# A change to a kernel

A Trainium2 kernel in raw Bass. Each change is traced through the code before it is run; then its result is given, and at the end why.

## The kernel

This version passes the check below. Parts that the changes do not touch are left out, as marked.

~~~python
from contextlib import ExitStack
import concourse.bass as bass
from concourse import mybir
ALU = mybir.AluOpType
ACT = mybir.ActivationFunctionType
AX = mybir.AxisListType
F32 = mybir.dt.float32
BF16 = mybir.dt.bfloat16
I32 = mybir.dt.int32
U32 = mybir.dt.uint32
LN_EPS = 1e-5
MASKED = -1e30
def loop_by(unroll, eng, count, step):
    rest = count % unroll
    for n in range(unroll + rest):
        step(n, n % unroll)
    with eng.Fori(1, count // unroll) as i:
        for n in range(rest, rest + unroll):
            step(unroll * i + n, n % unroll)
def fusion_program(nc, x, txt, ln1_g, ln1_b, w_patch, b_patch, ln2_g, ln2_b, cls_token, pos_emb,
                   w_attn, w_proj, gate_w, w1, b1, w2, b2, out):
    B, C, HH, _ = x.shape
    S, E = txt.shape[1:]
    PS = 16
    G = HH // PS
    T = 1 + G * G + S
    R = B * G
    PD = C * PS * PS
    PC = PD // 128
    EC = E // 128
    H, DK = 16, E // 16
    X, _, F = w1.shape
# ... lines 33 to 40 left out
    HG = 4
    NG = H // HG
    sorted_rows = nc.dram_tensor("sorted_rows", [NBLK * SLOT, ROW], F32)
    patch_rows = nc.dram_tensor("patch_rows", [R, G, E], F32)
    out_rows = out.rearrange("b t d -> (b t) d")
    with ExitStack() as ctx:
        def sb(name, shape, dt=F32):
            return ctx.enter_context(nc.sbuf_tensor(name, shape, dt))
        def sem(name):
            return ctx.enter_context(nc.semaphore(name))
# ... lines 51 to 54 left out
        def carver(room):
            taken = [0]
            def carve(width):
                taken[0] += width
                assert taken[0] <= room.shape[1]
                return room[:, taken[0] - width:taken[0]]
            return carve
        carve = carver(experts[:, X - 4:X - 1, :].rearrange("p e n -> p (e n)"))
        px = carve(C * PS * HH).rearrange("p (c n) -> p c n", c=C)[0:R]
        pxn = carve(2 * PD).rearrange("p (s n) -> p s n", s=2)[0:R]
        w_patch_sb = carve(PC * E).rearrange("p (c e) -> p c e", c=PC)
        w_nat = carve(4 * EC * E).rearrange("p (n e) -> p n e", n=4 * EC)
        b1_nat = carve(128)[0:X * FC]
        probs = experts[:, X - 1, 0:2 * H * T].rearrange("p (s h t) -> p s h t", s=2, h=H)[0:T]
        WORK = 7184
        work = sb("work", [128, WORK])
        carve = carver(work[:, :])
        pxT = carve(2 * PC * R).rearrange("p (s c r) -> p s c r", s=2, c=PC)
        pz = carve(2 * E).rearrange("p (s n) -> p s n", s=2)[0:R]
        b_patch_bc = carve(E)[0:R]
        ln2_g_bc = carve(E)[0:R]
        ln2_b_bc = carve(E)[0:R]
        pos_bc = carve(G * E).rearrange("p (w n) -> p w n", w=G)[0:R]
        cls_pos = carve(2 * E).rearrange("p (s n) -> p s n", s=2)[0:1]
        carve = carver(work[:, :])
# ... lines 80 to 87 stand in the diff
        x2 = carve(4 * E).rearrange("p (s n) -> p s n", s=2)[0:T]
        x2T = carve(EC * T).rearrange("p (k t) -> p k t", k=EC)
        carve = carver(work[:, :])
        hid = carve(2 * F).rearrange("p (s n) -> p s n", s=2)
        actT = carve(2 * F).rearrange("p (s c t) -> p s c t", s=2, c=FC)
        blk_out = carve(2 * E).rearrange("p (s n) -> p s n", s=2)
        blkT = carve(2 * E).rearrange("p (s c t) -> p s c t", s=2, c=EC)
        blk_in = carve(RING * ROW).rearrange("p (s n) -> p s n", s=RING)
        attn_w = sb("attn_w", [128, EC * 3 * E + EC * E])
        w_attnT = attn_w[:, 0:EC * 3 * E].rearrange("p (k n) -> p k n", k=EC)
        w_projT = attn_w[:, EC * 3 * E:].rearrange("p (k n) -> p k n", k=EC)
        b2_bc = attn_w[:, 0:X * E].rearrange("p (x e) -> p x e", x=X)
        gate_sb = sb("gate_sb", [128, EC, X])
        b1T = sb("b1T", [128, X * FC])
        ident = sb("ident", [128, 128])
        ident_bf = sb("ident_bf", [T, T], BF16)
# ... lines 104 to 112 stand in the diff
        px_six = sb("px_six", [R, G, C, 6])
        pz_six = sb("pz_six", [R, G, 6])
        pmv = sb("pmv", [R, G, 2])
        prs = sb("prs", [R, G, 2])
        zmv = sb("zmv", [R, G, 2])
        zrs = sb("zrs", [R, G, 2])
        six1 = sb("six1", [T, B, 6])
# ... lines 120 to 124 left out
        smax = sb("smax", [T, 2, H])
        rsum = sb("rsum", [T, H])
        logits = sb("logits", [T, B, X])
# ... lines 128 to 143 left out
        pos = sb("pos", [T, B], I32)
# ... lines 145 to 147 left out
        blk_ex = sb("blk_ex", [1, NBLK], I32)
        empty_row = sb("empty_row", [128, ROW])
        ones_f = sb("ones_f", [T, X])
        bank = [ctx.enter_context(nc.psum_tensor(f"bank{i}", [128, 512], F32)) for i in range(8)]
# ... lines 152 to 157 left out
        ld_tok = sem("ld_tok")
        ld_w = [sem(f"ld_w{e}") for e in range(X)]
        st_patch = [sem("st_patch0"), sem("st_patch1")]
        st_empty = sem("st_empty")
        st_rows = sem("st_rows")
        ld_blk = [sem(f"ld_blk{s}") for s in range(RING)]
        ld_b2 = sem("ld_b2")
# ... lines 165 to 172 stand in the diff
        px_rstd = sem("px_rstd")
        px_norm = sem("px_norm")
        px_T = sem("px_T")
        px_Tcopied = sem("px_Tcopied")
        pz_ps = sem("pz_ps")
        pz_biased = sem("pz_biased")
        pz_stats = sem("pz_stats")
# ... lines 180 to 188 left out
        wT_ps = sem("wT_ps")
        wT_copied = sem("wT_copied")
        ln1_chain = sem("ln1_chain")
        ln1_stats = sem("ln1_stats")
        ln1_pool = sem("ln1_pool")
        xn_scaled = sem("xn_scaled")
        xn_ready = sem("xn_ready")
# ... lines 196 to 202 stand in the diff
        max_done = sem("max_done")
        shifted = sem("shifted")
        exp_done = sem("exp_done")
        pT_ps = sem("pT_ps")
        pT_copied = sem("pT_copied")
        pv_ps = sem("pv_ps")
        rsum_done = sem("rsum_done")
        o_done = sem("o_done")
        oT_ps = sem("oT_ps")
        oT_copied = sem("oT_copied")
        proj_ps = sem("proj_ps")
        resid_done = sem("resid_done")
        ln2_chain = sem("ln2_chain")
        ln2_stats = sem("ln2_stats")
        ln2_pool = sem("ln2_pool")
        x2n_ready = sem("x2n_ready")
        x2_kept = sem("x2_kept")
        x2T_ps = sem("x2T_ps")
        x2T_copied = sem("x2T_copied")
        logit_ps = sem("logit_ps")
        logit_kept = sem("logit_kept")
# ... lines 224 to 231 left out
        blkT_ps = sem("blkT_ps")
        blkT_copied = sem("blkT_copied")
        hid_ps = sem("hid_ps")
        hid_copied = sem("hid_copied")
        hidT_ps = sem("hidT_ps")
        gelu_done = sem("gelu_done")
        y_ps = sem("y_ps")
# ... lines 239 to 262 stand in the diff
        @block.sync
        def _(sp):
            xv = x.rearrange("b c (h p) w -> c b h (p w)", p=PS)
            for c in range(C):
                sp.dma_start(px[:, c, :], xv[c]).then_inc(ld_x[c], 16)
            sp.dma_start(rows[T - S:T, :, RES:RES + E], txt.rearrange("b s e -> s b e")).then_inc(ld_txt, 16)
            sp.wait_ge(cls_done, 1)
            sp.dma_start(rows[0:1, :, RES:RES + E], cls_pos[:, 0:1, :].to_broadcast([1, B, E])).then_inc(ld_txt, 16)
            for w in range(G):
                sp.wait_ge(pz_done, w + 1)
                sp.dma_start(patch_rows[:, w, :], pz[:, w % 2, :]).then_inc(st_patch[w % 2], 16)
            for par in range(2):
                sp.wait_ge(st_patch[par], 8 * G)
            sp.dma_start(rows[1:1 + G * G, :, RES:RES + E],
# ... lines 277 to 281 left out
            sp.wait_ge(pT_ps, NG * B)
# ... lines 283 to 286 left out
            def load_block(k, slot):
                if not early(k, RING):
# ... lines 289 to 293 left out
        def _(pool):
            pool.memset(ident[:, :], 0.0).then_inc(pool_chain, 1)
            pool.memset(ident_bf[:, :], 0.0).then_inc(pool_chain, 1)
            pool.memset(mask_bf[:, :, :], 0.0).then_inc(pool_chain, 1)
            pool.memset(before[:, :], 1.0).then_inc(pool_chain, 1)
            pool.memset(ones_bf[:, :], 1.0).then_inc(pool_const, 1)
            pool.memset(ones_f[:, :], 1.0).then_inc(pool_const, 1)
# ... lines 301 to 307 stand in the diff
                               base=0, pattern=[[-1, T]], channel_multiplier=1).then_inc(pool_const, 1)
            pool.affine_select(out=mask_bf[:, :, :], in_=mask_bf[:, :, :], compare_op=ALU.is_ge, fill=MASKED,
# ... lines 310 to 316 stand in the diff
                      allow_small_or_imprecise_dtypes=True).then_inc(pool_const, 1)
            pool.iota(blk_no[:, :], pattern=[[1, NBLK]], base=0, channel_multiplier=0,
                      allow_small_or_imprecise_dtypes=True).then_inc(pool_const, 1)
            pool.iota(rows[:, :, TOK].bitcast(I32), pattern=[[T, B]], base=0, channel_multiplier=1)\
                .then_inc(pool_const, 1)
            pool.iota(empty_row[:, TOK:TOK + 1].bitcast(I32), pattern=[[0, 1]], base=NOBODY,
                      channel_multiplier=0).then_inc(pool_const, 1)
            pool.memset(rows[:, :, TOK + 1:ROW], 0.0).then_inc(pool_const, 1)
            pool.wait_ge(pool_const, 14)
            for k in range(NBLK):
                pool.dma_start(sorted_rows[k * SLOT:(k + 1) * SLOT, :], empty_row[:, :]).then_inc(st_empty, 16)
            def rstd(mv, rs, chain, base):
                n, m, _ = mv.shape
                pool.tensor_tensor(rs[:, :, 1], mv[:, :, 1], eps[0:n, 0:m], ALU.add).then_inc(chain, 1)
                pool.wait_ge(chain, base + 1)
                pool.tensor_tensor(rs[:, :, 0], rs[:, :, 1], minus_half[0:n, 0:m], ALU.pow).then_inc(chain, 1)
                pool.wait_ge(chain, base + 2)
                return pool.tensor_tensor(rs[:, :, 1], mv[:, :, 0], rs[:, :, 0], ALU.mult)
            pool.wait_ge(ld_patch, PATCH_LOADS)
            for w in range(G):
                ins = pool.tensor_tensor(pos_bc[:, w, :], pos_bc[:, w, :], ln2_b_bc, ALU.add)
            ins.then_inc(posb_done, 1)
            for w in range(G + 2):
                if w < G:
# ... lines 341 to 345 left out
            for par in range(2):
                pool.wait_ge(st_patch[par], 8 * G)
            pool.wait_ge(ld_txt, 32)
            pool.memset(v_aug[:, :, :, :], 1.0).then_inc(v_ones, 1)
            def ln1_rstd(n):
                g = slice(LN1_GROUPS[n].start, LN1_GROUPS[n].stop)
# ... lines 352 to 354 left out
            def normalise(n, par):
                pool.tensor_tensor(xn[:, par, :], rows[:, n, RES:RES + E],
                                   rs1[:, n, 0:1].to_broadcast([T, E]), ALU.mult).then_inc(xn_scaled, 1)
                pool.wait_ge(xn_scaled, n + 1)
                pool.tensor_tensor(xn[:, par, :], xn[:, par, :],
                                   rs1[:, n, 1:2].to_broadcast([T, E]), ALU.subtract).then_inc(xn_ready, 1)
            ln1_rstd(0)
# ... lines 362 to 371 stand in the diff
                    pool.wait_ge(ln2_pool, 4 * b + 3)
                    if not early(b, 2):
                        pool.wait_ge(x2T_ps, b - 1)
                    pool.tensor_tensor(x2[:, par, 0:E], x2[:, par, RES:RES + E],
                                       rs2[:, par, 0:1].to_broadcast([T, E]), ALU.mult).then_inc(ln2_pool, 1)
                    pool.wait_ge(ln2_pool, 4 * b + 4)
                    pool.tensor_tensor(x2[:, par, 0:E], x2[:, par, 0:E],
                                       rs2[:, par, 1:2].to_broadcast([T, E]), ALU.subtract).then_inc(x2n_ready, 1)
                    pool.wait_ge(x2n_ready, b + 1)
                    pool.tensor_copy(rows[:, b, 0:2 * E], x2[:, par, :]).then_inc(x2_kept, 1)
            attention_steps(pool, attention)
            pool.wait_ge(st_empty, 16 * NBLK)
            pool.wait_ge(x2_kept, B)
            pool.wait_ge(resid_done, B)
# ... lines 386 to 404 left out
        def _(act):
# ... lines 406 to 417 left out
            pos_v = pos_emb[0, 1:1 + G * G, :].rearrange("(a h w) e -> a h (w e)", a=1, w=G)
            act.dma_start(pos_bc.rearrange("r w e -> r (w e)"), pos_v.to_broadcast([B, G, G * E]))\
# ... lines 420 to 424 left out
            act.dma_start(gate_sb[:, :, :], gate_w.rearrange("(k p) x -> p k x", p=128)).then_inc(ld_const, 16)
            act.dma_start(b1_nat[:, :], b1.rearrange("x (c p) -> (x c) p", p=128)).then_inc(ld_const, 16)
            act.wait_ge(ld_patch, PATCH_LOADS)
            def patch_evict(w, par):
                act.wait_ge(px_T, w + 1)
                if not early(w, 2):
                    act.wait_ge(pz_ps, w - 1)
                for c in range(PC):
                    src = bank[2 * par + c // 3][:, (c % 3) * R:(c % 3 + 1) * R]
                    ins = act.activation(pxT[:, par, c, :], src, ACT.Identity,
                                         bias=pg[:, 1, c // 2, c % 2:c % 2 + 1],
                                         scale=pg[:, 0, c // 2, c % 2:c % 2 + 1])
                ins.then_inc(px_Tcopied, 1)
            loop_by(2, act, G, patch_evict)
            for n in range(3 * EC + EC):
                act.wait_ge(wT_ps, n + 1)
                dst = w_attnT[:, :, n * 128:(n + 1) * 128] if n < 3 * EC else \
                    w_projT[:, :, (n - 3 * EC) * 128:(n - 3 * EC + 1) * 128]
                act.activation(dst, bank[6][:, 0:EC * 128].rearrange("p (k n) -> p k n", k=EC),
# ... lines 444 to 459 stand in the diff
                        act.wait_ge(pv_ps, b)
# ... lines 461 to 481 stand in the diff
                        act.wait_ge(pv_ps, f - 1)
# ... lines 483 to 505 stand in the diff
            act.wait_ge(blk_ex_done, 1)
            def expert(k, par):
                e = act.value_load(blk_ex[0:1, bass.ds(k, 1)], min_val=0, max_val=X - 1)
                for c in range(FC):
                    if c % 4 == 0:
                        act.wait_ge(hidT_ps, 2 * k + c // 4 + 1)
                        if not early(k, 2):
                            act.wait_ge(y_ps, k - 1)
                    ins = act.activation(actT[:, par, c, :], bank[4 + c // 4][:, c % 4 * 128:(c % 4 + 1) * 128],
# ... lines 515 to 519 left out
        def _(pe):
            pe.wait_ge(pool_const, 7)
            def patch_T(w, par):
                pe.wait_ge(px_norm, w + 1)
                if not early(w, 2):
                    pe.wait_ge(px_Tcopied, w - 1)
                for c in range(PC):
                    ins = pe.transpose(bank[2 * par + c // 3][:, (c % 3) * R:(c % 3 + 1) * R],
                                       pxn[:, par, c * 128:(c + 1) * 128], ident[0:R, 0:R])
                ins.then_inc(px_T, 1)
            def patch_mm(w, par):
                pe.wait_ge(px_Tcopied, w + 1)
                if not early(w, 2):
                    pe.wait_ge(pz_biased, w - 1)
                for c in range(PC):
                    ins = pe.matmul(bank[4 + par][0:R, 0:E], pxT[:, par, c, :], w_patch_sb[:, c, :],
# ... lines 536 to 541 left out
            with pe.Fori(1, G // 2) as i:
# ... lines 543 to 546 left out
            patch_mm(G - 1, 1)
            for n in range(4 * EC):
# ... lines 549 to 551 left out
                    pe.wait_ge(wT_copied, n)
                for k in range(EC):
                    ins = pe.transpose(bank[6][:, k * 128:(k + 1) * 128],
                                       w_nat[:, n, k * 128:(k + 1) * 128], ident[:, :])
                ins.then_inc(wT_ps, 1)
            pe.wait_ge(wT_copied, 4 * EC)
# ... lines 558 to 589 stand in the diff
                                            xnT[:, par, k, :], start=(k == 0), stop=(k == EC - 1))
                    ins.then_inc(qk_ps, 1)
# ... lines 592 to 659 stand in the diff
            pe.matmul(bank[0][0:T, 0:B * X], before[:, :], picks, start=True, stop=False)
            for d in range(1, B):
                ins = pe.matmul(bank[0][0:T, d * X:B * X], ones_bf[:, :], picks[:, 0:(B - d) * X],
                                start=False, stop=(d == B - 1))
            pe.matmul(bank[1][0:T, 0:B * X], ones_bf[:, :], picks, start=True, stop=True).then_inc(rank_ps, 1)
            pe.wait_ge(blk_ex_done, 1)
            for e in range(X):
                pe.wait_ge(ld_w[e], 32)
            def block_T(k, slot):
                pe.wait_ge(ld_blk[slot], 16 // RING * (k - slot) + 16)
                if not early(k, 1):
                    pe.wait_ge(blkT_copied, k)
                for c in range(EC):
                    ins = pe.transpose(bank[6][:, c * 128:(c + 1) * 128],
                                       blk_in[:, slot, c * 128:(c + 1) * 128], ident[:, :])
                ins.then_inc(blkT_ps, 1)
            def hidden(k, par):
                e = pe.value_load(blk_ex[0:1, bass.ds(k, 1)], min_val=0, max_val=X - 1)
                pe.wait_ge(blkT_copied, k + 1)
                if not early(k, 2):
                    pe.wait_ge(hid_copied, 2 * (k - 1))
                for n in range(F // 512):
                    for c in range(EC):
                        ins = pe.matmul(bank[2 * par + n][:, :], blkT[:, par, c, :],
# ... lines 684 to 686 left out
            def hidden_T(k, par):
                for n in range(2):
                    pe.wait_ge(hid_copied, 2 * k + n + 1)
                    if not early(k, 1):
                        pe.wait_ge(gelu_done, 2 * k + n - 1)
                    for c in range(FC // 2):
                        ins = pe.transpose(bank[4 + n][:, c * 128:(c + 1) * 128],
                                           hid[:, par, (4 * n + c) * 128:(4 * n + c + 1) * 128], ident[:, :])
                    ins.then_inc(hidT_ps, 1)
            def down(k, par):
                e = pe.value_load(blk_ex[0:1, bass.ds(k, 1)], min_val=0, max_val=X - 1)
                if not early(k, 1):
                    pe.wait_ge(y_biased, k)
                for c in range(FC):
                    if c % 4 == 0:
                        pe.wait_ge(gelu_done, 2 * k + c // 4 + 1)
                    ins = pe.matmul(bank[7][:, 0:E], actT[:, par, c, :], w2_sb[:, bass.ds(e, 1), c, :],
# ... lines 704 to 712 left out
            block_T(0, 0)
            hidden(0, 0)
            block_T(1, 1)
            loop_by(RING, pe, NBLK - 2, turn)
            turn(NBLK - 2, 0, more=False)
            hidden_T(NBLK - 1, 1)
# ... lines 719 to 729 stand in the diff
            def patch_stats(w):
                for c in range(C):
                    if w == 0:
                        dve.wait_ge(ld_x[c], 16)
                    ins = dve.bn_stats(px_six[:, w, c, :], patches[:, c, w])
                ins.then_inc(p_chain, 1)
                dve.wait_ge(p_chain, w + 1)
                dve.bn_aggr(pmv[:, w, :], px_six[:, w, :, :]).then_inc(px_stats, 1)
            def patch_norm(w):
# ... lines 739 to 741 left out
                dve.tensor_scalar(pxn[:, w % 2, :].rearrange("r (c p q) -> r c p q", c=C, p=PS),
                                  patches[:, :, w], prs[:, w, 0:1], prs[:, w, 1:2],
                                  ALU.mult, ALU.subtract).then_inc(px_norm, 1)
            def proj_stats(w):
# ... lines 746 to 748 left out
                dve.tensor_tensor(pz[:, w % 2, :], bank[4 + w % 2][0:R, 0:E], b_patch_bc, ALU.add)\
                   .then_inc(pz_biased, 1)
                dve.wait_ge(pz_biased, w + 1)
# ... lines 752 to 754 left out
            def proj_norm(w):
                z = pz[:, w % 2, :]
                dve.wait_ge(pz_rstd, w + 1)
                dve.tensor_scalar(z, z, zrs[:, w, 0:1], zrs[:, w, 1:2], ALU.mult, ALU.subtract).then_inc(pz_chain, 1)
                dve.wait_ge(pz_chain, 3 * w + 2)
                dve.tensor_tensor(z, z, ln2_g_bc, ALU.mult).then_inc(pz_chain, 1)
# ... lines 761 to 764 left out
            for w in range(G + 2):
                if w + 1 < G:
                    patch_stats(w + 1)
                if w < G:
# ... lines 769 to 773 left out
            dve.wait_ge(ld_tok, 16)
            for n, entries in enumerate(LN1_GROUPS):
                for b in entries:
                    ins = dve.bn_stats(six1[:, b, :], rows[:, b, RES:RES + E])
                ins.then_inc(ln1_chain, 1)
                dve.wait_ge(ln1_chain, n + 1)
# ... lines 780 to 789 stand in the diff
                    if not early(b, 1):
                        dve.wait_ge(oT_ps, b)
                    dve.tensor_tensor(o_sb.rearrange("p (h d) -> p h d", h=H), ov[:, :, 0:DK],
# ... lines 793 to 809 stand in the diff
                    if not early(b, 2):
                        dve.wait_ge(x2_kept, b - 1)
# ... lines 812 to 824 stand in the diff
            steps = [0]
            def then(ins):
                steps[0] += 1
                ins.then_inc(r_chain, 1)
                dve.wait_ge(r_chain, steps[0])
            over_x = lambda v: v.unsqueeze(2).to_broadcast([T, B, X])
            over_b = lambda v: v.unsqueeze(1).to_broadcast([T, B, X])
            dve.wait_ge(logit_kept, B)
            then(dve.tensor_reduce(lmax[:, :], logits[:, :, :], AX.X, ALU.max))
            dve.tensor_tensor(lexp[:, :, :], logits[:, :, :], over_x(lmax[:, :]), ALU.subtract)\
               .then_inc(l_shifted, 1)
            then(dve.tensor_tensor(lkey[:, :, :], logits[:, :, :], over_x(lmax[:, :]), ALU.is_equal))
            then(dve.scalar_tensor_tensor(out=lkey[:, :, :], in0=lkey[:, :, :], scalar=float(-X),
                                          in1=over_b(expert_no[:, :]), op0=ALU.mult, op1=ALU.add))
            then(dve.tensor_reduce(lfirst[:, :], lkey[:, :, :], AX.X, ALU.min))
            then(dve.tensor_tensor(chosen[:, :, :], lkey[:, :, :], over_x(lfirst[:, :]), ALU.is_equal))
            dve.tensor_copy(chosen_bf[:, :, :], chosen[:, :, :]).then_inc(chosen_done, 1)
            dve.wait_ge(rank_ps, 1)
            then(dve.tensor_reduce(count[:, :], bank[1][0:T, 0:B * X].rearrange("p (b x) -> p x b", b=B),
                                   AX.X, ALU.add))
            then(dve.tensor_tensor(many[:, :, :], count[:, :].unsqueeze(2).to_broadcast([T, X, NFULL]),
                                   filled[:, :].unsqueeze(1).to_broadcast([T, X, NFULL]), ALU.is_gt))
            then(dve.tensor_reduce(nblk[:, :], many[:, :, :], AX.X, ALU.add))
            then(dve.tensor_tensor_scan(blk_end[:, :], ones_f[:, :], nblk[:, :], 0.0, ALU.mult, ALU.add))
            then(dve.tensor_tensor(start[:, :], blk_end[:, :], nblk[:, :], ALU.subtract))
            then(dve.tensor_scalar(start[:, :], start[:, :], float(SLOT), None, ALU.mult))
            then(dve.tensor_tensor(slot_of[:, :, :], bank[0][0:T, 0:B * X].rearrange("p (b x) -> p b x", b=B),
                                   over_b(start[:, :]), ALU.add))
            then(dve.tensor_tensor(slot_of[:, :, :], slot_of[:, :, :], chosen[:, :, :], ALU.mult))
            then(dve.tensor_reduce(pos_f[:, :], slot_of[:, :, :], AX.X, ALU.add))
            dve.tensor_copy(pos[:, :], pos_f[:, :]).then_inc(pos_done, 1)
            dve.wait_ge(l_exp, 1)
            then(dve.tensor_reduce(lsum[:, :], lexp[:, :, :], AX.X, ALU.add))
            dve.reciprocal(rows[:, :, WGT], lsum[:, :]).then_inc(weight_done, 1)
            then(dve.tensor_tensor(blk_cmp[:, :, :], blk_no[:, :].unsqueeze(2).to_broadcast([1, NBLK, X]),
                                   blk_end[0:1, :].unsqueeze(1).to_broadcast([1, NBLK, X]), ALU.is_ge))
            then(dve.tensor_reduce(blk_ex_f[:, :], blk_cmp[:, :, :], AX.X, ALU.add))
            dve.tensor_scalar(blk_ex[:, :], blk_ex_f[:, :], float(X - 1), None, ALU.min).then_inc(blk_ex_done, 1)
            dve.wait_ge(blk_ex_done, 1)
            dve.wait_ge(ld_b2, 16)
            def copy_block(k, par):
                dve.wait_ge(blkT_ps, k + 1)
                if not early(k, 2):
                    dve.wait_ge(hid_ps, 2 * (k - 1))
                dve.tensor_copy(blkT[:, par, :, :], bank[6][:, 0:E].rearrange("p (c t) -> p c t", c=EC))\
                   .then_inc(blkT_copied, 1)
            def copy_hidden(k, par):
                for n in range(2):
                    dve.wait_ge(hid_ps, 2 * k + n + 1)
                    if not early(k, 2):
                        dve.wait_ge(hidT_ps, 2 * (k - 2) + n + 1)
                    dve.tensor_copy(hid[:, par, n * 512:(n + 1) * 512], bank[2 * par + n][:, :])\
                       .then_inc(hid_copied, 1)
            def finish_block(k, slot):
# ... lines 879 to 882 left out
                if not early(k, 2):
                    dve.wait_ge(st_out[par], 8 * (k - par))
                dve.tensor_tensor(y, bank[7][:, 0:E], b2_bc[:, e, :], ALU.add).then_inc(y_biased, 1)
                dve.wait_ge(y_biased, k + 1)
                dve.wait_ge(ld_blk[slot], 16 // RING * (k - slot) + 16)
                dve.scalar_tensor_tensor(out=y, in0=y, scalar=blk_in[:, slot, WGT:WGT + 1],
                                         in1=blk_in[:, slot, RES:RES + E], op0=ALU.mult, op1=ALU.add)\
# ... lines 890 to 923 left out
~~~

## The check

Each version is built for the chip and then run in the instruction-level simulator with its race detector on. The run must end, and the outputs must be finite and agree with the reference within bounds. A version can fail by a data race, a semaphore race, a deadlock, NaN or inf, wrong values, a read of memory that it has not written, or a refusal by the build. The simulator fills memory that was never written with NaN and refuses most reads of bytes that still belong to an earlier tile.

## Change 1, to the kernel above

~~~diff
--- before.py
+++ after.py
@@ -80,8 +80,8 @@
         probsT = carve(H * T).rearrange("p (h t) -> p h t", h=H)[0:T]
         xn = carve(2 * E).rearrange("p (s n) -> p s n", s=2)[0:T]
         xnT = carve(2 * EC * T).rearrange("p (s k t) -> p s k t", s=2, k=EC)
-        qT = carve(2 * EC * T).rearrange("p (s k t) -> p s k t", s=2, k=EC)
-        kT_split = carve(2 * EC * 2 * T).rearrange("p (s k o t) -> p s k o t", s=2, k=EC, o=2)
+        qT = carve(EC * T).rearrange("p (k t) -> p k t", k=EC)
+        k_heads = carve(H * T).rearrange("p (k h t) -> p k h t", k=EC, h=H // EC)
         v_aug = carve(2 * H * (DK + 1)).rearrange("p (s h d) -> p s h d", s=2, h=H)[0:T]
         o_sb = carve(E)[0:T]
         oT = carve(EC * T).rearrange("p (k t) -> p k t", k=EC)
@@ -104,9 +104,7 @@
         mask_bf = sb("mask_bf", [T, HG, T], BF16)
         before = sb("before", [T, T], BF16)
         ones_bf = sb("ones_bf", [T, T], BF16)
-        part_no = sb("part_no", [128, 1], I32)
-        part_bit = sb("part_bit", [128, 1], I32)
-        parity_of = sb("parity_of", [128, 2])
+        head_of = sb("head_of", [128, H // EC])
         minus_half = sb("minus_half", [128, B])
         eps = sb("eps", [128, B])
         pg = sb("pg", [128, 2, C, PC // C])
@@ -165,8 +163,6 @@
         st_out = [sem("st_out0"), sem("st_out1")]
         pool_const = sem("pool_const")
         pool_chain = sem("pool_chain")
-        dve_const = sem("dve_const")
-        dve_chain = sem("dve_chain")
         cls_done = sem("cls_done")
         v_ones = sem("v_ones")
         px_stats = sem("px_stats")
@@ -196,7 +192,8 @@
         xnT_ps = sem("xnT_ps")
         xnT_copied = sem("xnT_copied")
         qk_ps = sem("qk_ps")
-        qk_copied = sem("qk_copied")
+        q_copied = sem("q_copied")
+        k_copied = sem("k_copied")
         v_ps = sem("v_ps")
         v_copied = sem("v_copied")
         scores_ps = sem("scores_ps")
@@ -239,24 +236,17 @@
         y_biased = sem("y_biased")
         blk_done = sem("blk_done")
         LN1_GROUPS = (range(0, 2), range(2, B))
-        def head_at(n):
-            g, j = n // HG, n % HG
-            return H // EC * (j // 2) + 2 * g + j % 2
         PATCH_LOADS = 16 * (PC // C + 2 * (PC // C) + 3 + 1)
         def attention_steps(eng, step):
-            def at(s, par):
-                if isinstance(s, int):
-                    step(s if s < B else None, s - 2 if 0 <= s - 2 < B else None,
-                         s - 3 if 0 <= s - 3 < B else None, par)
-                else:
-                    step(s, s - 2, s - 3, par)
             for s in range(4):
-                at(s, s % 2)
+                step(s, s % 2)
             with eng.Fori(2, B // 2 - 1) as i:
-                at(2 * i, 0)
-                at(2 * i + 1, 1)
+                step(2 * i, 0)
+                step(2 * i + 1, 1)
             for s in range(B - 2, B + 3):
-                at(s, s % 2)
+                step(s, s % 2)
+        def entry(n):
+            return n if not isinstance(n, int) or 0 <= n < B else None
         def early(index, least):
             return isinstance(index, int) and index < least
         block = ctx.enter_context(nc.Block())
@@ -301,7 +291,8 @@
             pool.memset(minus_half[:, :], -0.5)
             pool.memset(eps[:, :], LN_EPS).then_inc(pool_const, 1)
             pool.memset(empty_row[:, :], 0.0).then_inc(pool_chain, 1)
-            pool.wait_ge(pool_chain, 5)
+            pool.memset(head_of[:, :], 1.0).then_inc(pool_chain, 1)
+            pool.wait_ge(pool_chain, 6)
             pool.affine_select(out=ident[:, :], in_=ident[:, :], compare_op=ALU.not_equal, fill=1.0,
                                base=0, pattern=[[-1, 128]], channel_multiplier=1).then_inc(pool_const, 1)
             pool.affine_select(out=ident_bf[:, :], in_=ident_bf[:, :], compare_op=ALU.not_equal, fill=1.0,
@@ -310,7 +301,11 @@
                                base=0, pattern=[[0, HG], [-1, T]], channel_multiplier=1).then_inc(pool_const, 1)
             pool.affine_select(out=before[:, :], in_=before[:, :], compare_op=ALU.is_gt, fill=0.0,
                                base=0, pattern=[[1, T]], channel_multiplier=-1).then_inc(pool_const, 1)
-            pool.iota(part_no[:, :], pattern=[[0, 1]], base=0, channel_multiplier=1).then_inc(pool_const, 1)
+            pool.affine_select(out=head_of[:, :], in_=head_of[:, :], compare_op=ALU.is_ge, fill=0.0,
+                               base=0, pattern=[[-DK, H // EC]], channel_multiplier=1).then_inc(pool_chain, 1)
+            pool.wait_ge(pool_chain, 7)
+            pool.affine_select(out=head_of[:, :], in_=head_of[:, :], compare_op=ALU.is_ge, fill=0.0,
+                               base=DK - 1, pattern=[[DK, H // EC]], channel_multiplier=-1).then_inc(pool_const, 1)
             pool.iota(expert_no[:, :], pattern=[[1, X]], base=0, channel_multiplier=0,
                       allow_small_or_imprecise_dtypes=True).then_inc(pool_const, 1)
             pool.iota(filled[:, :], pattern=[[SLOT, NFULL]], base=0, channel_multiplier=0,
@@ -362,10 +357,11 @@
             normalise(0, 0)
             normalise(1, 1)
             ln1_rstd(1)
-            def attention(f, b, r, par):
-                if f is not None and not early(f, 1) and not (isinstance(f, int) and f + 1 >= B):
-                    pool.wait_ge(xnT_ps, f)
-                    normalise(f + 1, 1 - par)
+            def attention(s, par):
+                ahead, b = entry(s + 2), entry(s - 2)
+                if ahead is not None:
+                    pool.wait_ge(xnT_ps, s + 1)
+                    normalise(ahead, par)
                 if b is not None:
                     pool.wait_ge(ln2_stats, b + 1)
                     rstd(mv2[:, par:par + 1, :], rs2[:, par:par + 1, :], ln2_pool, 4 * b).then_inc(ln2_pool, 1)
@@ -444,16 +440,17 @@
                                ACT.Copy).then_inc(wT_copied, 1)
             act.wait_ge(wT_ps, 4 * EC + 1)
             act.activation(b1T[:, :], bank[6][:, 0:X * FC], ACT.Copy).then_inc(wT_copied, 1)
-            act.wait_ge(dve_const, 1)
             act.wait_ge(v_ones, 1)
-            def attention(f, b, r, par):
+            def copy_xnT(n, par):
+                act.wait_ge(xnT_ps, n + 1)
+                if not early(n, 2):
+                    act.wait_ge(v_ps, n - 1)
+                act.activation(xnT[:, par, :, :], bank[7][:, 0:EC * T].rearrange("p (k t) -> p k t", k=EC),
+                               ACT.Copy).then_inc(xnT_copied, 1)
+            copy_xnT(0, 0)
+            def attention(s, par):
+                n, f, e, b, r = entry(s + 1), entry(s), entry(s - 1), entry(s - 2), entry(s - 3)
                 A, BB = bank[0], bank[1]
-                if f is not None:
-                    act.wait_ge(xnT_ps, f + 1)
-                    if not early(f, 2):
-                        act.wait_ge(v_ps, f - 1)
-                    act.activation(xnT[:, par, :, :], A[:, 0:EC * T].rearrange("p (k t) -> p k t", k=EC),
-                                   ACT.Copy).then_inc(xnT_copied, 1)
                 def copy_pT(g):
                     act.wait_ge(pT_ps, NG * b + g + 1)
                     if g == 0 and not early(b, 1):
@@ -461,21 +458,33 @@
                     act.activation(probsT[:, HG * g:HG * (g + 1), :],
                                    bank[6 + g % 2][0:T, 0:HG * T].rearrange("p (h t) -> p h t", h=HG),
                                    ACT.Copy).then_inc(pT_copied, 1)
+                def exponentiate(g):
+                    act.wait_ge(shifted, NG * e + g + 1)
+                    p = probs[:, 1 - par, HG * g:HG * (g + 1), :]
+                    act.activation(p, p, ACT.Exp, scale=float(DK) ** -0.5).then_inc(exp_done, 1)
                 if b is not None:
                     copy_pT(0)
                     copy_pT(1)
                 if f is not None:
                     act.wait_ge(qk_ps, f + 1)
-                    if not early(f, 2):
-                        act.wait_ge(scores_ps, NG * (f - 1))
-                    qk = A[:, 0:2 * EC * T].rearrange("p (n k t) -> p n k t", n=2, k=EC)
-                    act.activation(qT[:, par, :, :], qk[:, 0], ACT.Copy)
-                    act.activation(kT_split[:, par, :, 0, :], qk[:, 1], ACT.Copy, scale=parity_of[:, 0:1])
-                    act.activation(kT_split[:, par, :, 1, :], qk[:, 1], ACT.Copy, scale=parity_of[:, 1:2])\
-                       .then_inc(qk_copied, 1)
+                    if not early(f, 1):
+                        act.wait_ge(scores_ps, NG * f)
+                    act.activation(qT[:, :, :], A[:, 0:EC * T].rearrange("p (k t) -> p k t", k=EC),
+                                   ACT.Copy).then_inc(q_copied, 1)
                 if b is not None:
                     copy_pT(2)
                     copy_pT(3)
+                if e is not None:
+                    exponentiate(0)
+                    exponentiate(1)
+                if n is not None:
+                    copy_xnT(n, 1 - par)
+                if r is not None:
+                    act.wait_ge(x2T_ps, r + 1)
+                    if not early(r, 1):
+                        act.wait_ge(logit_ps, r)
+                    act.activation(x2T[:, :, :], A[:, 0:EC * T].rearrange("p (k t) -> p k t", k=EC),
+                                   ACT.Copy).then_inc(x2T_copied, 1)
                 if f is not None:
                     act.wait_ge(v_ps, f + 1)
                     if not early(f, 2):
@@ -483,23 +492,16 @@
                     act.activation(v_aug[:, par, :, 0:DK],
                                    BB[0:T, 0:E].rearrange("p (h d) -> p h d", h=H), ACT.Copy)\
                        .then_inc(v_copied, 1)
+                if e is not None:
+                    exponentiate(2)
                 if b is not None:
                     act.wait_ge(oT_ps, b + 1)
                     if not early(b, 1):
                         act.wait_ge(proj_ps, b)
                     act.activation(oT[:, :, :], BB[:, 0:EC * T].rearrange("p (k t) -> p k t", k=EC),
                                    ACT.Copy).then_inc(oT_copied, 1)
-                if r is not None:
-                    act.wait_ge(x2T_ps, r + 1)
-                    if not early(r, 1):
-                        act.wait_ge(logit_ps, r)
-                    act.activation(x2T[:, :, :], A[:, 0:EC * T].rearrange("p (k t) -> p k t", k=EC),
-                                   ACT.Copy).then_inc(x2T_copied, 1)
-                if f is not None:
-                    for g in range(NG):
-                        act.wait_ge(shifted, NG * f + g + 1)
-                        p = probs[:, par, HG * g:HG * (g + 1), :]
-                        act.activation(p, p, ACT.Exp, scale=float(DK) ** -0.5).then_inc(exp_done, 1)
+                if e is not None:
+                    exponentiate(3)
             attention_steps(act, attention)
             act.wait_ge(l_shifted, 1)
             act.activation(lexp[:, :, :], lexp[:, :, :], ACT.Exp).then_inc(l_exp, 1)
@@ -558,32 +560,48 @@
             pe.wait_ge(ld_const, 32)
             pe.transpose(bank[6][:, 0:X * FC], b1_nat[:, :], ident[0:X * FC, 0:X * FC]).then_inc(wT_ps, 1)
             pe.wait_ge(wT_copied, 4 * EC + 1)
-            def attention(f, b, r, par):
+            def norm_T(n, par):
+                pe.wait_ge(xn_ready, n + 1)
+                for k in range(EC):
+                    ins = pe.transpose(bank[7][:, k * T:(k + 1) * T], xn[:, par, k * 128:(k + 1) * 128],
+                                       ident[0:T, 0:T])
+                ins.then_inc(xnT_ps, 1)
+            norm_T(0, 0)
+            pe.wait_ge(px_Tcopied, G)
+            pe.wait_ge(pz_biased, G)
+            def attention(s, par):
+                n, f, b, r = entry(s + 1), entry(s), entry(s - 2), entry(s - 3)
                 A, BB = bank[0], bank[1]
                 def probs_T(g):
                     pe.wait_ge(exp_done, NG * b + g + 1)
-                    if not (early(b, 1) and g < 2):
+                    if g >= 2:
                         pe.wait_ge(pT_copied, NG * b + g - 1)
+                    elif g == 1 and f is not None:
+                        pe.wait_ge(xnT_copied, f + 1)
+                    elif g == 0 and not early(b, 1):
+                        pe.wait_ge(o_done, b)
                     for j in range(HG):
                         ins = pe.transpose(bank[6 + g % 2][0:T, j * T:(j + 1) * T],
                                            probs[:, par, HG * g + j, :], ident[0:T, 0:T])
                     ins.then_inc(pT_ps, 1)
-                if f is not None:
-                    pe.wait_ge(xn_ready, f + 1)
-                    if early(f, 1):
-                        pe.wait_ge(px_Tcopied, G)
-                        pe.wait_ge(pz_biased, G)
-                    if not early(f, 4):
-                        pe.wait_ge(logit_kept, f - 3)
-                    for k in range(EC):
-                        ins = pe.transpose(A[:, k * T:(k + 1) * T], xn[:, par, k * 128:(k + 1) * 128],
-                                           ident[0:T, 0:T])
-                    ins.then_inc(xnT_ps, 1)
+                def weighted_v(g):
+                    for h in range(HG * g, HG * (g + 1)):
+                        ins = pe.matmul(bank[6][0:T, h * (DK + 1):(h + 1) * (DK + 1)], probsT[:, h, :],
+                                        v_aug[:, par, h, :], start=True, stop=True)
+                    if g == NG - 1:
+                        ins.then_inc(pv_ps, 1)
+                def scores(g):
+                    c, h = HG * g // (H // EC), HG * g % (H // EC)
+                    pe.matmul(bank[2 + g][0:T, 0:HG * T], qT[:, c, :],
+                              k_heads[:, c, h:h + HG, :].rearrange("p h t -> p (h t)"),
+                              start=False, stop=True).then_inc(scores_ps, 1)
                 if b is not None:
                     probs_T(0)
                     probs_T(1)
                 if f is not None:
                     pe.wait_ge(xnT_copied, f + 1)
+                    if not early(f, 4):
+                        pe.wait_ge(x2T_copied, f - 3)
                     for m in range(2 * EC):
                         for k in range(EC):
                             ins = pe.matmul(A[:, m * T:(m + 1) * T], w_attnT[:, k, m * 128:(m + 1) * 128],
@@ -592,68 +610,73 @@
                 if b is not None:
                     probs_T(2)
                     probs_T(3)
-                    pe.wait_ge(pT_copied, NG * (b + 1))
-                    pe.wait_ge(v_copied, b + 1)
-                    if f is not None:
-                        pe.wait_ge(qk_copied, f + 1)
-                    else:
-                        pe.wait_ge(logit_kept, b - 1)
-                    for n in range(H):
-                        h = head_at(n)
-                        ins = pe.matmul(A[0:T, h * (DK + 1):(h + 1) * (DK + 1)], probsT[:, n, :],
-                                        v_aug[:, par, h, :], start=True, stop=True)
-                    ins.then_inc(pv_ps, 1)
                 if f is not None:
                     if not early(f, 3):
                         pe.wait_ge(resid_done, f - 2)
+                    if not early(f, 4):
+                        pe.wait_ge(logit_kept, f - 3)
                     for k in range(EC):
                         ins = pe.matmul(BB[0:T, 0:E], xnT[:, par, k, :], w_attnT[:, k, 2 * E:3 * E],
                                         start=(k == 0), stop=(k == EC - 1))
                     ins.then_inc(v_ps, 1)
-                    pe.wait_ge(qk_copied, f + 1)
                     for g in range(NG):
                         if not early(f, 1):
                             pe.wait_ge(shifted, NG * (f - 1) + g + 1)
                         pe.matmul(bank[2 + g][0:T, 0:HG * T], ident_bf[:, :],
                                   mask_bf[:, :, :].rearrange("p h t -> p (h t)"), start=True, stop=False)
-                    for c in range(EC):
-                        for g in range(NG):
-                            ins = pe.matmul(bank[2 + g][0:T, 2 * c * T:2 * (c + 1) * T],
-                                            qT[32 * g:32 * g + 32, par, c, :],
-                                            kT_split[32 * g:32 * g + 32, par, c, :, :].rearrange("p o t -> p (o t)"),
-                                            start=False, stop=(c == EC - 1))
-                            if c == EC - 1:
-                                ins.then_inc(scores_ps, 1)
+                if b is not None:
+                    pe.wait_ge(pT_copied, NG * (b + 1))
+                    pe.wait_ge(v_copied, b + 1)
+                    weighted_v(0)
+                    weighted_v(1)
+                if n is not None:
+                    norm_T(n, 1 - par)
+                if b is not None:
+                    weighted_v(2)
+                    weighted_v(3)
+                if f is not None:
+                    pe.wait_ge(q_copied, f + 1)
+                    pe.wait_ge(k_copied, f + 1)
+                if r is not None:
+                    pe.wait_ge(x2n_ready, r + 1)
+                    if f is None:
+                        pe.wait_ge(x2T_copied, r)
+                    for k in range(EC):
+                        ins = pe.transpose(A[:, k * T:(k + 1) * T], x2[:, 1 - par, k * 128:(k + 1) * 128],
+                                           ident[0:T, 0:T])
+                    ins.then_inc(x2T_ps, 1)
+                if f is not None:
+                    for g in range(NG - 1):
+                        scores(g)
                 if b is not None:
                     pe.wait_ge(o_done, b + 1)
                     if f is not None:
                         pe.wait_ge(v_copied, f + 1)
                     else:
                         pe.wait_ge(resid_done, b)
+                        pe.wait_ge(logit_kept, b - 1)
                     for k in range(EC):
                         ins = pe.transpose(BB[:, k * T:(k + 1) * T], o_sb[:, k * 128:(k + 1) * 128],
                                            ident[0:T, 0:T])
                     ins.then_inc(oT_ps, 1)
+                if f is not None:
+                    scores(NG - 1)
+                if b is not None:
+                    pe.wait_ge(oT_copied, b + 1)
                 if r is not None:
-                    pe.wait_ge(x2n_ready, r + 1)
+                    pe.wait_ge(x2T_copied, r + 1)
                     if b is None:
                         pe.wait_ge(logit_kept, r)
+                        pe.wait_ge(resid_done, B)
                     for k in range(EC):
-                        ins = pe.transpose(A[:, k * T:(k + 1) * T], x2[:, 1 - par, k * 128:(k + 1) * 128],
-                                           ident[0:T, 0:T])
-                    ins.then_inc(x2T_ps, 1)
-                if b is not None:
-                    pe.wait_ge(oT_copied, b + 1)
+                        ins = pe.matmul(BB[0:T, E:E + X], x2T[:, k, :], gate_sb[:, k, :],
+                                        start=(k == 0), stop=(k == EC - 1))
+                    ins.then_inc(logit_ps, 1)
+                if b is not None:
                     for k in range(EC):
                         ins = pe.matmul(BB[0:T, 0:E], oT[:, k, :], w_projT[:, k, :],
                                         start=(k == 0), stop=(k == EC - 1))
                     ins.then_inc(proj_ps, 1)
-                if r is not None:
-                    pe.wait_ge(x2T_copied, r + 1)
-                    for k in range(EC):
-                        ins = pe.matmul(A[0:T, 0:X], x2T[:, k, :], gate_sb[:, k, :],
-                                        start=(k == 0), stop=(k == EC - 1))
-                    ins.then_inc(logit_ps, 1)
             attention_steps(pe, attention)
             pe.wait_ge(chosen_done, 1)
             picks = chosen_bf[:, :, :].rearrange("p b x -> p (b x)")
@@ -719,11 +742,6 @@
             down(NBLK - 1, 1)
         @block.vector
         def _(dve):
-            dve.wait_ge(pool_const, 14)
-            dve.tensor_scalar(part_bit[:, :], part_no[:, :], DK, None, ALU.bitwise_and).then_inc(dve_chain, 1)
-            dve.wait_ge(dve_chain, 1)
-            dve.tensor_scalar(parity_of[:, 0:1], part_bit[:, :], 0.0, None, ALU.is_equal)
-            dve.tensor_scalar(parity_of[:, 1:2], part_bit[:, :], 0.0, None, ALU.is_gt).then_inc(dve_const, 1)
             dve.wait_ge(ld_cls, 32)
             dve.tensor_tensor(cls_pos[:, 0, :], cls_pos[:, 0, :], cls_pos[:, 1, :], ALU.add).then_inc(cls_done, 1)
             patches = px.rearrange("r c (p w q) -> r c w p q", p=PS, w=G)
@@ -780,10 +798,21 @@
                 for b in entries:
                     ins = dve.bn_aggr(mv1[:, b, :], six1[:, b, :])
                 ins.then_inc(ln1_stats, 1)
-            def attention(f, b, r, par):
+            dve.wait_ge(pool_const, 14)
+            def attention(s, par):
+                f, b, r = entry(s), entry(s - 2), entry(s - 3)
                 A, BB = bank[0], bank[1]
-                if b is not None:
-                    ov = A[0:T, 0:H * (DK + 1)].rearrange("p (h d) -> p h d", h=H)
+                if f is not None:
+                    dve.wait_ge(q_copied, f + 1)
+                    if not early(f, 1):
+                        dve.wait_ge(scores_ps, NG * f)
+                    for c in range(EC):
+                        k_c = A[:, (EC + c) * T:(EC + c + 1) * T]
+                        ins = dve.tensor_tensor(k_heads[:, c, :, :], k_c.unsqueeze(1).to_broadcast([128, H // EC, T]),
+                                                head_of[:, :].unsqueeze(2).to_broadcast([128, H // EC, T]), ALU.mult)
+                    ins.then_inc(k_copied, 1)
+                if b is not None:
+                    ov = bank[6][0:T, 0:H * (DK + 1)].rearrange("p (h d) -> p h d", h=H)
                     dve.wait_ge(pv_ps, b + 1)
                     dve.reciprocal(rsum[:, :], ov[:, :, DK]).then_inc(rsum_done, 1)
                     dve.wait_ge(rsum_done, b + 1)
@@ -793,17 +822,21 @@
                                       rsum[:, :].unsqueeze(2).to_broadcast([T, H, DK]), ALU.mult)\
                        .then_inc(o_done, 1)
                 if f is not None:
-                    for g in range(NG):
-                        sv = bank[2 + g][0:T, 0:HG * T].rearrange("p (h t) -> p h t", h=HG)
-                        mx = smax[:, par, HG * g:HG * (g + 1)]
-                        dve.wait_ge(scores_ps, NG * f + g + 1)
-                        dve.tensor_reduce(mx, sv, AX.X, ALU.max).then_inc(max_done, 1)
-                        dve.wait_ge(max_done, NG * f + g + 1)
-                        if not early(f, 2):
-                            dve.wait_ge(pT_ps, NG * (f - 2) + g + 1)
-                        dve.tensor_tensor(probs[:, par, HG * g:HG * (g + 1), :], sv,
-                                          mx.unsqueeze(2).to_broadcast([T, HG, T]), ALU.subtract)\
-                           .then_inc(shifted, 1)
+                    for g in range(NG + 1):
+                        if g < NG:
+                            dve.wait_ge(scores_ps, NG * f + g + 1)
+                            dve.tensor_reduce(smax[:, par, HG * g:HG * (g + 1)],
+                                              bank[2 + g][0:T, 0:HG * T].rearrange("p (h t) -> p h t", h=HG),
+                                              AX.X, ALU.max).then_inc(max_done, 1)
+                        if g >= 1:
+                            heads = slice(HG * (g - 1), HG * g)
+                            dve.wait_ge(max_done, NG * f + g)
+                            if g == 1 and not early(f, 2):
+                                dve.wait_ge(pT_ps, NG * (f - 1))
+                            dve.tensor_tensor(probs[:, par, heads, :],
+                                              bank[1 + g][0:T, 0:HG * T].rearrange("p (h t) -> p h t", h=HG),
+                                              smax[:, par, heads].unsqueeze(2).to_broadcast([T, HG, T]),
+                                              ALU.subtract).then_inc(shifted, 1)
                 if b is not None:
                     res = x2[:, par, RES:RES + E]
                     dve.wait_ge(proj_ps, b + 1)
@@ -812,13 +845,10 @@
                     dve.tensor_tensor(res, BB[0:T, 0:E], rows[:, b, RES:RES + E], ALU.add).then_inc(resid_done, 1)
                     dve.wait_ge(resid_done, b + 1)
                     dve.bn_stats(six2[:, par, :], res).then_inc(ln2_chain, 1)
+                    dve.wait_ge(ln2_chain, b + 1)
                 if r is not None:
                     dve.wait_ge(logit_ps, r + 1)
-                    if b is not None:
-                        dve.wait_ge(ln2_chain, b + 1)
-                    dve.tensor_copy(logits[:, r, :], A[0:T, 0:X]).then_inc(logit_kept, 1)
-                elif b is not None:
-                    dve.wait_ge(ln2_chain, b + 1)
+                    dve.tensor_copy(logits[:, r, :], BB[0:T, E:E + X]).then_inc(logit_kept, 1)
                 if b is not None:
                     dve.bn_aggr(mv2[:, par, :], six2[:, par, :]).then_inc(ln2_stats, 1)
             attention_steps(dve, attention)
~~~

### Trace

1. Hunks in order.
   - Carve: `qT` loses its two slots; `kT_split` becomes `k_heads` of H*T columns in `work`.
   - Constants: `part_no`, `part_bit`, `parity_of` go; `head_of` [128, H//EC] arrives.
   - Semaphores: `dve_const`, `dve_chain` go; `qk_copied` splits into `q_copied`, `k_copied`.
   - Driver: `attention_steps` passes `s`, `entry` masks it; `head_at` goes.
   - Pool: memset and two selects for `head_of`; `normalise` runs at s+2.
   - ACT: `copy_xnT` from bank 7, `exponentiate` one step later, x2T copy earlier.
   - PE: `norm_T` to bank 7, `weighted_v` to bank 6, `scores` with K=128, logits in bank 1 columns E:E+X.
   - DVE: masked k copy, o from bank 6, staggered max and shift, logits from bank 1.

2. Sizes. The old `head_at` needs EC=2, since `H // EC * (j // 2)` must reach every head. Hence E=256, DK=16, H//EC=8. Attention columns were 36T+2336: probsT 16T, xn 512, xnT 4T, qT 4T, kT_split 8T, v_aug 544, o_sb 256, oT 2T, x2 1024, x2T 2T. Now qT 2T and k_heads 16T give 42T+2336. Does that fit 7184? It does for T up to 115. T is not printed (T = 1+G*G+S), but HG*T ≤ 512 bounds it at 128, so only 116 to 128 would trip the assert. This remains a small open risk.

3. `head_of`. Memsets on `pool_chain` are ident, ident_bf, mask_bf, before, empty_row, head_of: 6, matching `wait_ge(pool_chain, 6)`. The first select keeps p-16h >= 0 and raises it to 7; after `wait_ge(pool_chain, 7)` the second keeps 15+16h-p >= 0. The result is 1 exactly for 16h <= p <= 16h+15. `pool_const`: three memsets, ident, ident_bf, mask_bf, before make 7; head_of replaces the part_no iota as 8; five iotas and the rows memset make 14. PE's wait for 7 still covers the same producers. DVE waits for 14 before its first use.

4. Removed waits. ACT loses `wait_ge(dve_const, 1)` but keeps `wait_ge(v_ones, 1)`; Pool issues that memset after its own `wait_ge(pool_const, 14)`. The only use that needed parity_of is gone. The v_ones memset follows both `st_patch` waits and `ld_txt` 32, so overlays on old patch buffers stay ordered.

5. Indices. s=0: n=1, f=0, others None. s=2: e=1, b=0. s=3: r=0. Loop trips start at s=4 and end at B-3, where s+2=B-1 is still valid. The tail runs B-2 to B+2, and r=B-1 is last. For symbolic s, `early` is False; at s=4, f>=4, b>=2, r>=1, so every such False is right.

6. Bank 7. `norm_T(0)` writes before the `px_Tcopied` wait; the patch phase uses banks 0 to 5 and the wT phase 6, so nothing pends there in printed code. At s=1, norm_T(2) follows `wait_ge(xnT_copied, f + 1)` = 2. From s=2, it also follows `pT_copied` >= 4(b+1), which covers g=3. Going back, `probs_T(1)` waits `xnT_copied` f+1, and probs_T(3) waits for copy g=1. At s=B with f None, no norm_T(B) exists. Closed.

7. Bank 6. Could `weighted_v` overwrite a copy in progress? `wait_ge(pT_copied, NG * (b + 1))` precedes it. Could the next probs_T(0) overwrite what DVE still divides? Entry b waits `o_done` b, the finished division of b-1. 16*17=272 columns fit the bank. Each head is one matmul, so later start=True clears lose no data: the Trainium skill's PSUM page says `first_mm` clears bits, not data.

8. Bank 0. ACT reads q columns, DVE reads k columns of the same bank. DVE waits `q_copied` f+1, so the two reads never overlap. PE's x2T transposes come after `q_copied` and `k_copied` f+1, and the next qk waits `x2T_copied` f-3; at s=4 this is 1, the r=0 transpose of step 3. With f None the wait is `x2T_copied` r. Closed on all trips.

9. Bank 1. Step s writes v, oT, logits, proj. v waits `resid_done` f-2 (proj of entry s-3) and `logit_kept` f-3 (entry s-4). oT waits `v_copied` f+1, logits follow `oT_copied`. Does DVE read logits while PE still writes proj? DVE waits `proj_ps` b+1 before resid, and the logits copy comes afterwards. In the tail without b, `logit_kept` r and `resid_done` B cover the writes. With b but no f, `resid_done` b and `logit_kept` b-1 do. Proj's start after the finished logits group clears only bits.

10. Banks 2 to 5. Mask g waits `shifted` 4(f-1)+g+1, the last DVE reader of that bank. `scores(g)` accumulates without start on the mask's bits, with no other group in that bank. c=4g//8 and h=4g%8 give heads 0-3, 4-7, 8-11, 12-15; probs, probsT and v use that same natural order. Zeros outside head h make the K=128 product exactly the head's 16-row product.

11. DVE multiply: one PSUM input, one SBUF input, within the PSUM page's limit of one PSUM tensor; all start at partition 0. Writes to `k_heads` wait `scores_ps` 4f; qT writes wait the same. In the stagger, at g the shift waits `max_done` 4f+g, which is reduce g-1, and reads bank 1+g = 2+(g-1). The probs overwrite waits `pT_ps` 4(f-1), all of entry f-2.

12. Remaining slots. Pool's normalise(s+2) waits `xnT_ps` s+1, the reader of that xn parity. xnT reuse waits `v_ps` n-1, entry n-2. v_aug reuse waits `pv_ps` f-1 (entry f-2). oT, x2T and o_sb wait `proj_ps`, `logit_ps` and `oT_ps`.

13. Cycles. PE at s needs exponentials of s-2 from ACT step s-1, whose shifts came from DVE step s-2. ACT's copies 0-3 need PE's probs_T, and copy 0 also `pv_ps` b from PE's last step; its q copy sits between copies 1 and 2, after PE's qk. exponentiate(0) uses shifts of s-1, whose scores PE issued last step. norm_T needs xn from Pool step s-1. PE's scores(3) comes after oT, which needs o_done; DVE makes o before softmax, so DVE is not waiting on scores there. ACT copies v after x2T; PE issues x2T before it waits `v_copied`. x2n of s-3 comes from DVE and Pool step s-1. No cycle appears. The last steps use the same order with parts missing.

14. The riskiest access is logits sharing bank 1 with proj, closed by `dve.wait_ge(proj_ps, b + 1)` ahead of the copy and by `logit_kept` f-3 ahead of v. No fault was found; the unprinted T against the carve bound and the left-out lines are the residual doubt. The forecast is a pass.

Verdict before the run: it passes the check (chance of passing: 88 in 100).

### Result

The version failed with a data race.

~~~text
PsumBankConflict: PSUM bank conflict (core 0): PE WRITE(bank1) and the earlier Activation READ(bank1) both use PSUM bank 1, partitions 0-31, and nothing orders them: the earlier instruction is Activation instruction #65 and engine PE is only synchronized with Activation instructions through #64.
Prior Instruction I-731 : ACT Activation wait:S[v_ps]>=1 out=[dt.float32@work_set+4844:[[7184, 114], [17, 16], [1, 16]]] in=[dt.float32@bank1_set:[[512, 114], [1, 256]], 0, 1, 0] func=ActivationFunctionType.Copy  update:S[v_copied]++1
Current Instruction I-1481 :  PE Matmult out=[dt.float32@bank1_set:[[512, 114], [1, 256]]] in=[dt.float32@attn_w_set+512:[[2048, 128], [1, 256]], dt.float32@work_set+2564:[[7184, 128], [1, 114]]] start_tensor_calc=True stop_tensor_calc=False tile_size=(128, 128) tile_position=(0, 0) 
~~~

## Trying a fix

The prior instruction is ACT's v copy of entry 0: it waits `v_ps` >= 1, reads bank 1 and writes work+4844, slot 0 of `v_aug`. The current one is PE's first v matmul of entry 1: T is 114, and work+2564 is 1824+512+228, slot 1 of `xnT`. The change set it off by moving `copy_xnT(n, 1 - par)` ahead of the v copy in ACT's step. PE's `xnT_copied` >= 2 is now met by ACT #64, just before the copy, #65. At s=1, `b` is None, and the `resid_done` and `logit_kept` waits are skipped. From s=2 `pT_copied` covers the previous copy, and from s=3 also the earlier oT wait. The repair can supply `v_copied` >= f before v's write; waiting there keeps the new ACT order. Other printed bank reuses have their waits.

~~~diff
--- before.py
+++ after.py
@@ -612,4 +612,6 @@
                     probs_T(3)
                 if f is not None:
+                    if not early(f, 1):
+                        pe.wait_ge(v_copied, f)
                     if not early(f, 3):
                         pe.wait_ge(resid_done, f - 2)
~~~

At s=1 PE now waits for `v_copied` >= 1, so entry 0's bank 1 read ends before entry 1's v matmul. The awaited copy belongs to ACT's previous step and needs only `v_ps` f and, later, `pv_ps` f-2, both issued by PE in earlier steps, so no cycle forms. Increment f+1 follows this v write, so the count is safe. The remaining risk is a second fault that this early stop hid, in the loop or the tail. Chance of passing: 86 in 100.

The patched version passed the check.

The pass confirms that the v order was the only fault this check finds. The patched version was not run on a chip. It cures the race and keeps the change. The lost overlap is unsafe; for f >= 2 the wait repeats existing order. "needs only `v_ps` f and, later, `pv_ps` f-2" is false: ACT issues in order, so the copy also follows `copy_xnT` and, later, `exponentiate`. No other place needs mending.

## Why change 1 failed

Before the change, ACT copied `xnT` of entry 1 in the step after the v copy of entry 0, so `pe.wait_ge(xnT_copied, f + 1)` covered the bank 1 read.

The Trainium skill's PSUM page says a TensorE write meeting a ScalarE read on one bank and quadrant raises `PSUM_COLLISION` and spoils the read. Nothing orders the two accesses on a chip either; whether they overlap in time there was not tested.

The trace in hindsight. Step 9 went wrong. It recorded "v waits `resid_done` f-2 (proj of entry s-3) and `logit_kept` f-3 (entry s-4)" without running s=1, where the guards remove both. It also listed "oT waits `v_copied` f+1" as protection, though that wait sits under `if b is not None` and so first appears at s=2. Step 5 checked that `early` is False at symbolic trips, not what still orders the trips where it is True.

Writing out ACT at s=0 (q copy, `copy_xnT(1, 1)`, v copy) next to PE's waits up to v at s=1 (`xnT_copied` 1, `xn_ready` 2, `q_copied` 1 and `k_copied` 1 at s=0, then `xnT_copied` 2) shows that none reaches the v copy. The patched version adds `v_copied` 1 to that list.

Step 2's doubt about room also closes: with T at 114, 42·114 + 2336 = 7124 fits 7184. Step 8 skipped s=1 for bank 0 as well, but there PE's `pe.wait_ge(k_copied, f + 1)` at s=0 does order it.

To carry over. When a software pipeline moves a copy to an earlier place on its engine, list which later copies its semaphore used to imply, and run the first trips, where `early` guards and absent stages drop the explicit waits.
